# A change to a kernel

A Trainium2 kernel in Tile. Each change is traced through the code before it is run; then its result is given, and at the end why.

## The inputs

From the reference program:

~~~python
kernel_name = 'mk_conv_preact_d2_conv_nchw256_27b024'
~~~

The reference program's inputs, by name, type and shape:

~~~text
x: float32 [8, 256, 64, 64]
L0_conv_w1: float32 [32, 256]
L0_conv_b1: float32 [32]
L0_conv_w2: float32 [32, 256]
L0_conv_b2: float32 [32]
L0_conv_w3: float32 [256, 256]
L0_conv_b3: float32 [256]
L0_conv_bn1_g: float32 [320]
L0_conv_bn1_b: float32 [320]
L0_conv_bn1_m: float32 [320]
L0_conv_bn1_v: float32 [320]
L0_conv_cw1: float32 [32, 320]
L0_conv_bn2_g: float32 [32]
L0_conv_bn2_b: float32 [32]
L0_conv_bn2_m: float32 [32]
L0_conv_bn2_v: float32 [32]
L0_conv_cw2: float32 [288, 32]
L0_conv_cb2: float32 [288]
L1_conv_Wq: float32 [256, 256]
L1_conv_bq: float32 [256]
L1_conv_Wk: float32 [256, 256]
L1_conv_bk: float32 [256]
L1_conv_Wv: float32 [256, 256]
L1_conv_bv: float32 [256]
L1_conv_Wp: float32 [64, 2]
L1_conv_bp: float32 [64]
L1_conv_Wfc: float32 [2304, 256]
L1_conv_w1: float32 [256, 1, 3, 3]
L1_conv_w2: float32 [256, 1, 3, 3]
L1_conv_rate1: float32 []
L1_conv_rate2: float32 []
~~~

## The kernel

This version passes the check below. Parts that the changes do not touch are left out, as marked.

~~~python
from contextlib import ExitStack
import numpy as np
import concourse.bass as bass
import concourse.tile as tile
from concourse import mybir
from concourse.masks import make_identity
from concourse._compat import with_exitstack
F32 = mybir.dt.float32
BF16 = mybir.dt.bfloat16
AF = mybir.ActivationFunctionType
ALU = mybir.AluOpType
AX = mybir.AxisListType
PSUM = bass.MemoryType.PSUM
DRAM = bass.MemoryType.DRAM
P = 128
C = 256
NCT = C // P
H = W = 64
HW = H * W
R = 8
BAND = R * W
NB = H // R
GN_EPS = 1e-5
BN_EPS = 1e-5
REL = 32
KK = 9
NQR = P // REL
SR = R // NQR
SHARE = C // REL
PIECE = SR * W
RUN = (SR - 1) * (W + 2) + W
TG = 2, 3
HP = W + 2
HR = R + 2
HEADS = 4
HD = C // HEADS
KA = 7
PAD = KA // 2
WP = W + 2 * PAD
TQ = 8
NT = W // TQ
NQ = TQ * TQ
RP = R + 2 * PAD
KW = TQ + 2 * PAD
NKEY = KW * KW
CHUNK = R * KW
NPROB = 2 * CHUNK
NEG = -1.0e30
TABLES = "natural_log_exp_and_others"
AHEAD = NB + 4
AHEAD0 = AHEAD + NB + 1
STEPS = NCT * NT // 2
TAPS_AT = (1, 2, 3, 4, 5), (0, 2, 4)
PRODUCTS_AT = ((1, 2),) * 5, ((7, 14, 10), (9, 17, 13), (12, 20, 16))
CB3, CBQ, CBK, CBP, CWP0, CWP1, CW1, CW2, CBV = 0, 1, 2, 3, 4, 5, 6, 15, 24
NCHAN = 25
PG, PB, PM, PV, PB21, PG2, PB2, PM2, PV2, PCB2 = 0, 3, 6, 9, 12, 13, 14, 15, 16, 17
NPAR = 26
RLOC, RR1, RR2 = 0, WP, WP + 1
NROW = WP + 2
def taps(first, last, i, j):
    r0, r1 = max(first, 1 - i), min(last, H + 1 - i)
    return r0, r1, max(0, 1 - j), min(W, W + 1 - j)
@with_exitstack
def conv_layers_kernel(ctx: ExitStack, tc: tile.TileContext, ins: dict, out: bass.AP):
    nc = tc.nc
    x_in = ins["x"]
    B = x_in.shape[0]
    const = ctx.enter_context(tc.tile_pool(name="const", bufs=1))
    def x_tile(use, b, i):
        bufs = {"xs": 1, "xc": 2, "xr": 2}[use]
        return w0.tile([P, NCT, BAND], F32, tag=use, name=f"{use}_{b}_{i}", bufs=bufs)
    def load_x(b, i, use, t=None):
        t = x_tile(use, b, i) if t is None else t
        nc.sync.dma_start(
            out=t, in_=x_in[b].rearrange("(t p) n -> p t n", p=P)[:, :, i * BAND : (i + 1) * BAND]
        )
        return t
    late = []
    def load(name, shape, src=None, now=True):
        t = const.tile(shape, F32, name=f"c_{name}")
        late.append(lambda: nc.scalar.dma_start(out=t, in_=ins[name] if src is None else src))
        if now:
            late.pop()()
        return t
    nc.scalar.preload_act_table_set(TABLES)
    gmat = load("gmat", [P, P])
    par = load("par", [P, NPAR])
    chan = load("chan", [P, NCT, NCHAN], ins["chan"].rearrange("(t p) n -> p t n", p=P))
    rowp = load("rowp", [P, NROW], ins["rowp"].partition_broadcast(P))
    w12 = load("w12", [P, NCT, 2 * REL], ins["w12"].rearrange("(t p) n -> p t n", p=P))
    w3 = load("w3", [P, NCT, C], ins["w3"].rearrange("(t p) n -> p t n", p=P))
    c1 = load("c1", [P, 3, REL])
    gq = load("gq", [P, P])
    gc = load("gc", [P, NCT, P])
    c2 = load("c2", [P, KK, P], now=False)
    wq = load("wq", [P, NCT, C], ins["wq"].rearrange("(t p) n -> p t n", p=P), now=False)
    wk = load("wk", [P, NCT, C], ins["wk"].rearrange("(t p) n -> p t n", p=P), now=False)
    wv = load("wv", [P, NCT, C], ins["wv"].rearrange("(t p) n -> p t n", p=P), now=False)
    wfc_in = ins["wfc"].rearrange("(t p) k n -> p t k n", p=P)
    wfc = load("wfc", [P, NCT, KK - 1, C], wfc_in[:, :, : KK - 1], now=False)
    ident = const.tile([P, P], F32, name="ident")
    make_identity(nc, ident)
    mask = load("mask", [P, NKEY], now=False)
    probs = [const.tile([P, 2, NPROB], F32, name=f"prob_{i}") for i in range(3)]
    x3n = [const.tile([P, R, HP], F32, name=f"x3n_{ct}") for ct in range(NCT)]
    h2n = [const.tile([P, SR, HP], F32, name=f"h2n_{i}") for i in range(2)]
    for t in probs + x3n + h2n:
        nc.gpsimd.memset(t, 0.0)
    def inverse_root(v):
        nc.scalar.activation(v, v, AF.Ln)
        nc.scalar.activation(v, v, AF.Exp, scale=-0.5)
    def rstd_(out_, var, eps):
        nc.vector.tensor_scalar(out_, var, eps, None, ALU.add)
        inverse_root(out_)
    bn1s = const.tile([P, 3], F32, name="bn1s")
    bn1b = const.tile([P, 3], F32, name="bn1b")
    bn2s = const.tile([P, 1], F32, name="bn2s")
    bn2b = const.tile([P, 1], F32, name="bn2b")
    for s, t, g, b_, m, v, n, p in (
        (bn1s, bn1b, PG, PB, PM, PV, 3, P),
        (bn2s, bn2b, PG2, PB2, PM2, PV2, 1, P),
    ):
        rstd_(s, par[:p, v : v + n], BN_EPS)
# ... lines 125 to 127 left out
    bq = const.tile([P, NCT], F32, name="bq")
    for ct in range(NCT):
        nc.vector.tensor_scalar(bq[:, ct : ct + 1], chan[:, ct, CBQ : CBQ + 1], HD**-0.5, None, ALU.mult)
    rate1, rate2 = rowp[:, RR1 : RR1 + 1], rowp[:, RR2 : RR2 + 1]
    bv = const.tile([P, NCT], F32, name="bv")
    for ct in range(NCT):
        nc.vector.tensor_mul(bv[:, ct : ct + 1], chan[:, ct, CBV : CBV + 1], rate1)
    loc = rowp[:, RLOC : RLOC + WP]
    pecol = const.tile([P, W], F32, name="pecol")
    perow = const.tile([P, WP], F32, name="perow")
    nc.vector.tensor_scalar(
        pecol, loc[:, PAD : PAD + W], chan[:, 0, CWP0 : CWP0 + 1], chan[:, 0, CBP : CBP + 1], ALU.mult, ALU.add
    )
    nc.vector.tensor_scalar(perow, loc, chan[:, 0, CWP1 : CWP1 + 1], None, ALU.mult)
    stat = ctx.enter_context(tc.tile_pool(name="stat", bufs=2))
    w0 = ctx.enter_context(tc.tile_pool(name="l0", bufs=2))
    w1 = ctx.enter_context(tc.tile_pool(name="l1", bufs=2))
    ps = ctx.enter_context(tc.tile_pool(name="ps", bufs=1, space=PSUM))
    dram = ctx.enter_context(tc.tile_pool(name="dram", bufs=3 * NB, space=DRAM))
    def layer1_loads():
        last = w1.tile([P, NCT, 1, C], F32, tag="oc", name="last")
        for f in late:
            f()
        nc.scalar.dma_start(out=last, in_=wfc_in[:, :, KK - 1 :])
        def first():
            nc.vector.tensor_scalar(wv, wv, rate1, None, ALU.mult)
        def difference(kt):
            nc.vector.tensor_sub(wfc[:, kt], wfc[:, kt], last[:, kt].to_broadcast([P, KK - 1, C]))
        return [first, lambda: difference(0), lambda: difference(1)]
    class Image:
        def __init__(self):
            self.x2, self.x3, self.x3q, self.xg, self.xc, self.x1 = {}, {}, {}, {}, {}, {}
            self.yp, self.vc, self.vd, self.vt, self.xr, self.pe = {}, {}, {}, {}, {}, {}
            self.qb, self.kb, self.hid, self.sums = {}, {}, {}, {}
    images = [Image() for b in range(B)]
    place, later = [0], []
    def after(n, f):
        later.append((place[0] + n, f))
    def advance():
        place[0] += 1
        ready = [f for p, f in later if p <= place[0]]
        later[:] = [d for d in later if d[0] > place[0]]
        for f in ready:
            f()
    def gn_affine(sts, means, name, done):
        n = len(sts)
        mv = stat.tile([P, n, 2], F32, name=f"mv_{name}", tag=f"mv{n}")
        for ct, st in enumerate(sts):
            nc.vector.bn_aggr(mv[:, ct, :], st)
        mean, var = mv[:, :, 0], mv[:, :, 1]
        gm, d, sc, bi = (stat.tile([P, n], F32, name=f"{v}_{name}", tag=f"{v}{n}") for v in ("gm", "d", "sc", "bi"))
        def group_means(v, k):
            pg = ps.tile([P, n], F32, name=f"pg_{name}_{k}", tag="gen", bufs=4)
            nc.tensor.matmul(pg, means, v, start=True, stop=True)
            return pg
        def a1():
            pg = group_means(mean, 0)
            after(2, lambda: a2(pg))
        def a2(pg):
            nc.vector.tensor_copy(gm, pg)
            for ct in range(n):
                c = slice(ct, ct + 1)
                nc.vector.tensor_scalar(d[:, c], pg[:, c], mean[:, c], None, ALU.subtract)
                nc.vector.tensor_scalar(d[:, c], d[:, c], d[:, c], var[:, c], ALU.mult, ALU.add)
            after(5, a3)
        def a3():
            pg = group_means(d, 1)
            after(2, lambda: a4(pg))
        def a4(pg):
            nc.vector.tensor_scalar(sc, pg, GN_EPS, None, ALU.add)
            after(2, a5)
        def a5():
            inverse_root(sc)
            after(4, a6)
        def a6():
            for ct in range(n):
                c = slice(ct, ct + 1)
                nc.vector.tensor_scalar(bi[:, c], gm[:, c], sc[:, c], -1.0, ALU.mult, ALU.mult)
            done(sc, bi)
        after(3, a1)
    def first_stats(b, i, use="xs", t=None, n=9):
        im = images[b]
        if i == 0:
            im.st0 = stat.tile([P, NCT, NB, 6], F32, tag="st", name=f"st0_{b}")
        x = load_x(b, i, use, t)
        def take():
            for ct in range(NCT):
                nc.vector.bn_stats(im.st0[:, ct, i, :], x[:, ct, :])
        after(n, take)
        return x
    def scaled_weights(b):
        im = images[b]
        def scale(sc, bi):
            im.w12s = w0.tile([P, NCT, 2 * REL], F32, tag="w12s", name=f"w12s_{b}", bufs=1)
            im.w3s = w0.tile([P, NCT, C], F32, tag="w3s", name=f"w3s_{b}", bufs=1)
            for kt in range(NCT):
                nc.scalar.activation(im.w12s[:, kt], w12[:, kt], AF.Copy, scale=sc[:, kt : kt + 1])
                nc.scalar.activation(im.w3s[:, kt], w3[:, kt], AF.Copy, scale=sc[:, kt : kt + 1])
            after(5, lambda: through(bi))
        def through(bi):
            pb = ps.tile([P, 1 + NCT], F32, tag="gen", name=f"pb_{b}", bufs=4)
            for m, to, w in ((0, 0, w12), (0, 64, w12), (1, 0, w3[:, :, :P]), (2, 0, w3[:, :, P:])):
                for kt in range(NCT):
                    nc.tensor.matmul(
                        pb[to : to + w.shape[2], m : m + 1], w[:, kt], bi[:, kt : kt + 1],
                        start=(kt == 0), stop=(kt == NCT - 1),
                    )
            after(2, lambda: biases(pb))
        def biases(pb):
            im.bias = w0.tile([P, 1 + NCT], F32, tag="bias", name=f"bias_{b}")
            nc.vector.tensor_add(im.bias[:, 0:1], pb[:, 0:1], par[:, PB21 : PB21 + 1])
            for ct in range(NCT):
                nc.vector.tensor_add(
                    im.bias[:, 1 + ct : 2 + ct], pb[:, 1 + ct : 2 + ct], chan[:, ct, CB3 : CB3 + 1]
                )
        gn_affine([im.st0[:, ct] for ct in range(NCT)], gmat, f"a{b}", scale)
    def small_maps(b, i, home):
        im = images[b]
        p12 = home[:, 2 * P :].rearrange("p (r c) -> p r c", r=R // 2)
        for kt in range(NCT):
            for u in range(2):
                nc.tensor.matmul(
                    p12[64 * u : 64 * u + 64], im.w12s[:, kt, :],
                    im.xc[i][:, kt, u * BAND // 2 : (u + 1) * BAND // 2],
                    start=(kt == 0), stop=(kt == NCT - 1),
                )
        im.x2[i] = w0.tile([P, HR, W], F32, tag="x2", name=f"x2_{b}_{i}", bufs=2)
        return lambda u: write_maps(b, i, p12, u)
    def write_maps(b, i, p12, half):
        im = images[b]
        t, bias = im.x2[i], im.bias
        for u in half:
# ... lines 260 to 266 left out
            nc.scalar.activation(
                t[96:128, r : r + R // 2, :], p12[o + 32 : o + 64], AF.Identity, bias=bias[o + 32 : o + 64, 0:1]
            )
        if half[-1] == 0:
# ... lines 271 to 280 left out
    def value_maps(b, i, mt, alone):
        im = images[b]
        if mt == 0:
            im.x3[i] = dram.tile([C, R, HP], F32, tag="x3", name=f"x3_{b}_{i}")
        p3 = ps.tile([P, BAND], F32, tag="gen", name=f"p3_{b}_{i}_{mt}", bufs=4)
        for kt in range(NCT):
            nc.tensor.matmul(
                p3, im.w3s[:, kt, mt * P : (mt + 1) * P], im.xc[i][:, kt, :],
                start=(kt == 0), stop=(kt == NCT - 1),
            )
        p3 = p3.rearrange("p (r c) -> p r c", r=R)
        nc.scalar.activation(x3n[mt][:, :, 1 : 1 + W], p3, AF.Identity, bias=im.bias[:, 1 + mt : 2 + mt])
        queue = nc.scalar if alone else nc.sync
        queue.dma_start(out=im.x3[i][mt * P : (mt + 1) * P], in_=x3n[mt])
    def pieces(v, q):
        return v.rearrange("(g s) n -> g s n", s=SHARE)[:, :, q * PIECE : (q + 1) * PIECE]
    def values_by_group(b, i):
        im = images[b]
        t = im.x3q[i] = w0.tile([P, SHARE, SR + 2, HP], F32, tag="x3q", name=f"x3q_{b}_{i}", bufs=2)
        x3 = {j: im.x3[j].rearrange("(g s) r c -> g s r c", s=SHARE) for j in range(max(i - 1, 0), min(i + 2, NB))}
        for q in range(NQR):
            d = t[q * REL : (q + 1) * REL]
            lo, hi = max(q * SR - 1, 0), min(q * SR + SR + 1, R)
            nc.sync.dma_start(out=d[:, :, lo - q * SR + 1 : hi - q * SR + 1], in_=x3[i][:, :, lo:hi])
            if q == 0 and i == 0:
                nc.gpsimd.memset(d[:, :, 0], 0.0)
            elif q == 0:
                nc.sync.dma_start(out=d[:, :, 0], in_=x3[i - 1][:, :, R - 1])
            if q == NQR - 1 and i == NB - 1:
                nc.gpsimd.memset(d[:, :, SR + 1], 0.0)
            elif q == NQR - 1:
                nc.sync.dma_start(out=d[:, :, SR + 1], in_=x3[i + 1][:, :, 0])
    def x_by_group(b, i, alone):
        tag, pool = ("ex", w1) if alone else ("xg", w0)
        t = pool.tile([P, SHARE, SR, W], F32, tag=tag, name=f"xg_{b}_{i}", bufs=3 if alone else 2)
        images[b].xg[i] = t
        nc.sync.dma_start(out=t.rearrange("p s r c -> p (s r c)"), in_=ins["xg"][b, i])
    def hidden_maps(b, i, alone):
        im = images[b]
        hids = []
        h2 = h2n[i % 2][:, :, :W]
        def hidden(t):
            n = P if t == 0 else 96
            hid = w0.tile([P, R, W], F32, tag="hid", name=f"hid_{b}_{i}_{t}", bufs=2)
            nc.scalar.activation(
                hid[:n], im.x2[i][:n, t : t + R, :], AF.Relu, bias=bn1b[:n, t : t + 1], scale=bn1s[:n, t : t + 1]
            )
            hids.append(hid)
        def conv(home, first, last, start, stop):
            ph = home[:, 2 * P : 3 * P].rearrange("p (r c) -> p r c", r=SR)
            for t in range(first, last):
                n = P if t == 0 else 96
                for q in range(NQR):
                    nc.tensor.matmul(
                        ph[q * REL : (q + 1) * REL], c1[:n, t], hids[t][:n, q * SR : (q + 1) * SR],
                        start=(t == start), stop=(t == stop),
                    )
            return ph
        def relu(v):
            nc.scalar.activation(h2, v, AF.Relu, bias=bn2b, scale=bn2s)
        def one(home):
            ph = conv(home, 0, 2, 0, 1)
            after(1, lambda: hidden(2))
            after(2, lambda: nc.scalar.copy(h2, ph))
        def two(home):
            ph = conv(home, 2, 3, 2, 2)
            after(1, lambda: nc.vector.tensor_add(h2, ph, h2))
            after(3, lambda: relu(h2))
        hidden(0)
        after(3 if alone else 5, lambda: hidden(1))
        if alone:
            home = ps.tile([P, 4 * P], F32, tag="acc", name=f"ph_{b}_{i}")
            after(7, lambda: conv(home, 0, 2, 0, 2))
            after(8, lambda: hidden(2))
            after(12, lambda: after(4, lambda ph=conv(home, 2, 3, 0, 2): relu(ph)))
        return [two, one]
    def tap_weights(b, i, u, alone, at):
        im = images[b]
        first, n = TG[alone] * u, min(TG[alone], KK - TG[alone] * u)
        pw = ps.tile([P, n, SR * HP], F32, tag="gen", name=f"pw_{b}_{i}_{u}", bufs=4)
        for j in range(n):
            nc.tensor.matmul(
                pw[:, j], c2[:, first + j], h2n[i % 2].rearrange("p r c -> p (r c)"), start=True, stop=True
            )
        def product(j):
            k = first + j
            if alone and j == n - 1:
                prod = w1.tile([P, NCT, RP, W], F32, tag="yp", name=f"prod_{b}_{i}_{k}", bufs=3)
                prod = prod.rearrange("p t r c -> p (t r c)")[:, : SHARE * SR * HP]
                prod = prod.rearrange("p (s n) -> p s n", s=SHARE)
            else:
                prod = w0.tile([P, SHARE, SR * HP], F32, tag="prod", name=f"prod_{b}_{i}_{k}", bufs=2)
            at = k // 3 * HP + k % 3
            nc.vector.scalar_tensor_tensor(
                prod[:, :, :RUN], pw[:, j, :RUN].unsqueeze(1).to_broadcast([P, SHARE, RUN]),
                par[:, PCB2 + k : PCB2 + k + 1],
                im.x3q[i].rearrange("p s r c -> p s (r c)")[:, :, at : at + RUN], ALU.add, ALU.mult,
            )
            if alone and j == n - 1:
                after(9, lambda: gather(prod))
            else:
                nc.gpsimd.tensor_add(im.xg[i], im.xg[i], rows(prod))
            if k == KK - 2 + (not alone):
                if alone:
                    after(13, combine)
                after(14 if alone else 7, take)
        def rows(v):
            return v.rearrange("p s (r c) -> p s r c", c=HP)[..., :W]
        def gather(prod):
            if u == 0:
                im.part = score_tile(f"sum_{b}_{i}").rearrange("p t (s r c) -> p t s r c", r=SR, c=W)
            for t in range(2):
                nc.tensor.matmul(
                    im.part[:, t], ident, rows(prod)[:, t * SHARE // 2 : (t + 1) * SHARE // 2],
                    start=(u == 0), stop=(u == KK // n - 1),
                )
        def combine():
            x = im.xg[i].rearrange("p s r c -> p (s r c)")
            nc.vector.tensor_add(x, im.part.rearrange("p t s r c -> p (t s r c)"), x)
        def take():
            x = im.xg[i]
            if i == 0:
                im.st1 = stat.tile([P, 2 * NB, 6], F32, tag="st1", name=f"st1_{b}")
            for t in range(2):
                v = x[:, t * SHARE // 2 : (t + 1) * SHARE // 2].rearrange("p s r c -> p (s r c)")
                nc.vector.bn_stats(im.st1[:, 2 * i + t, :], v)
            im.x1[i] = dram.tile([C, BAND], F32, tag="x1", name=f"x1_{b}_{i}")
            if alone:
                after(9, lambda: keep(nc.scalar))
            else:
                keep(nc.sync)
        def keep(queue):
            for q in range(NQR):
                v = im.xg[i][q * REL : (q + 1) * REL].rearrange("p s r c -> p s (r c)")
                queue.dma_start(out=pieces(im.x1[i], q), in_=v)
        for j in range(n):
            after(at[j], lambda j=j: product(j))
    def norm_rows(b):
        im = images[b]
        def keep(sc, bi):
            both = stat.tile([P, 2], F32, name=f"both_{b}", tag="both")
            nc.vector.tensor_copy(both[:, 0:1], sc)
            nc.vector.tensor_copy(both[:, 1:2], bi)
            after(3, lambda: by_channel(both))
        def by_channel(both):
            pg = ps.tile([P, NCT, 2], F32, tag="gen", name=f"pgc_{b}", bufs=4)
            for ct in range(NCT):
                nc.tensor.matmul(pg[:, ct], gc[:, ct], both, start=True, stop=True)
            after(2, lambda: take(pg))
        def take(pg):
            im.aff = stat.tile([P, NCT, 2], F32, name=f"aff_{b}", tag="aff")
            nc.vector.tensor_copy(im.aff, pg)
        gn_affine([im.st1], gq, f"b{b}", keep)
    def load_rows(b, i):
        im = images[b]
        yp = im.yp[i] = w1.tile([P, NCT, RP, W], F32, tag="yp", name=f"yp_{b}_{i}", bufs=3)
        x1 = {j: im.x1[j].rearrange("(t p) (r c) -> p t r c", p=P, r=R) for j in range(max(i - 1, 0), min(i + 2, NB))}
        for ct in range(NCT):
            nc.sync.dma_start(out=yp[:, ct, PAD : PAD + R], in_=x1[i][:, ct])
            if i:
                nc.sync.dma_start(out=yp[:, ct, :PAD], in_=x1[i - 1][:, ct, R - PAD :])
            if i < NB - 1:
                nc.sync.dma_start(out=yp[:, ct, PAD + R :], in_=x1[i + 1][:, ct, :PAD])
    def normalise(b, i, ct):
        im = images[b]
        v = im.yp[i][:, ct, PAD if i == 0 else 0 : PAD + R if i == NB - 1 else RP]
        nc.scalar.activation(v, v, AF.Identity, bias=im.aff[:, ct, 1:2], scale=im.aff[:, ct, 0:1])
    def strided(v, at, *dims):
        return bass.AP(v.tensor, v.offset + at, [v.ap[0], *dims])
    def value_rows(j):
        first, last = (PAD, R + 1) if j == 0 else (0, R) if j < NB else (R - 1, R + PAD)
        return first, last, first if j < NB else 0
    def values(b, j, half):
        im = images[b]
        if half == 0:
            tag, bufs = ("ex", 3) if (b, j) == (0, 1) else ("vc", 1)
            im.vc[j] = w1.tile([P, R // 2, C], F32, tag=tag, name=f"vc_{b}_{j}", bufs=bufs)
        vc, yp = im.vc[j], im.yp[min(j, NB - 1)]
        first, last, _ = value_rows(j)
        pv = ps.tile([P, 2, C], F32, tag="gen", name=f"pv_{b}_{j}_{half}", bufs=4)
# ... lines 461 to 470 left out
        def take():
            nc.scalar.copy(vc[:, 2 * half : 2 * half + n], pv[:, :n])
        return take
    def store_values(b, j):
        im = images[b]
        vc = im.vc[j]
        vd = im.vd[j] = dram.tile([R + 1, WP, C], F32, tag="v", name=f"vd_{b}_{j}")
        first, last, at = value_rows(j)
# ... lines 479 to 486 left out
    def mirror_rows(b, j):
        vd = images[b].vd[j]
        for d in range(1, PAD + 1):
            to, at = (PAD - d, PAD + d) if j == 0 else (PAD + d, PAD - d)
            nc.sync.dma_start(out=vd[to], in_=vd[at])
    def value_tile(b, j, u):
        im = images[b]
        vd = im.vd[j]
        vt = im.vt[j, u] = w1.tile([CHUNK, 2, C], F32, tag="vt", name=f"vt_{b}_{j}_{u}", bufs=11)
        at, n = (0, R) if j < NB else (1, 2 * PAD)
        for g in range(2):
            c0 = (2 * u + g) * TQ
            nc.sync.dma_start(out=vt[: n * KW, g], in_=vd[at : at + n, c0 : c0 + KW])
    def new_keys(i):
        return 2 * PAD if i else PAD, PAD + R if i == NB - 1 else KW
    def position(b, i):
        first, last = new_keys(i)
        n, a = last - first, i * R + first
        pe = images[b].pe[i] = w1.tile([P, KW - PAD, W], F32, tag="pe", name=f"pe_{b}_{i}", bufs=1)
# ... lines 506 to 513 left out
        kept[i] = dram.tile([P, n, W], F32, tag=f"pe{i}", name=f"pe_{i}", bufs=1)
        after(9, lambda: nc.sync.dma_start(out=kept[i], in_=pe[:, :n]))
    kept = {}
    def key_block(b, i, ct):
        im = images[b]
        if (i, ct) not in im.kb:
            kb = im.kb[i, ct] = w1.tile([P, KW, WP], F32, tag="kb", name=f"kb_{b}_{i}_{ct}", bufs=3)
            if i:
                nc.gpsimd.tensor_copy(kb[:, : 2 * PAD], im.kb[i - 1, ct][:, R:])
    def queries(b, i, ct):
# ... lines 524 to 526 left out
        qb = im.qb[i, ct] = w1.tile([P, NT, TQ, TQ], F32, tag="qb", name=f"qb_{nm}")
        pq = ps.tile([P, R, W], F32, tag="gen", name=f"pq_{nm}", bufs=4)
# ... lines 529 to 537 left out
    def keys(b, i, ct):
        im = images[b]
        first, last = new_keys(i)
# ... lines 541 to 544 left out
        for a in range(first, last, R):
            n = min(R, last - a)
            pk = ps.tile([P, R, W], F32, tag="gen", name=f"pk_{b}_{i}_{ct}_{a}", bufs=4)
# ... lines 548 to 567 left out
        def reflect():
            for d in range(1, PAD + 1):
                to, at = (PAD - d, PAD + d) if i == 0 else (last - 1 + d, last - 1 - d)
                nc.scalar.copy(kb[:, to], kb[:, at])
# ... lines 572 to 574 left out
    def score_tile(nm):
        return ps.tile([P, 2, 512], F32, tag="sco", name=f"sco_{nm}")
    def scores(b, i, ct, m, sco):
        im = images[b]
        qb, kb = im.qb[i, ct], im.kb[i, ct]
        for t in range(2):
            for h in range(2):
                c0 = (2 * m + t) * TQ
                nc.tensor.matmul(
                    score_of(sco, h, m)[half[t]], qb[half[h], 2 * m + t].rearrange("p r c -> p (r c)"),
                    kb[half[h], :, c0 : c0 + KW], start=True, stop=True,
                )
    def score_of(sco, h, m):
        return sco[:, h, m % 2 * NKEY : (m % 2 + 1) * NKEY]
    def masked(nm, m, sco):
        prob = probs[turn[0] % len(probs)]
        turn[0] += 1
        nmax = w1.tile([P, 2], F32, tag="nmax", name=f"nmax_{nm}", bufs=4)
        for h in range(2):
            nc.vector.tensor_tensor_reduce(
                prob[:, h, :NKEY], score_of(sco, h, m), mask, -1.0, 3.0e38, ALU.add, ALU.min, nmax[:, h : h + 1]
            )
        return prob, nmax
    def exponentials(nm, prob, nmax):
        tot = w1.tile([P, 2], F32, tag="tot", name=f"tot_{nm}", bufs=4)
        for h in range(2):
            nc.scalar.activation(
                prob[:, h, :NKEY], prob[:, h, :NKEY], AF.Exp, bias=nmax[:, h : h + 1], scale=-1.0,
                accum_out=tot[:, h : h + 1],
            )
        return tot
    def probabilities(prob, tot):
        nc.vector.reciprocal(tot, tot)
        for h in range(2):
            nc.scalar.activation(prob[:, h, :NKEY], prob[:, h, :NKEY], AF.Copy, scale=tot[:, h : h + 1])
    def transposed(nm, prob):
        ptp = ps.tile([CHUNK, 2, 2, P], F32, tag="gen", name=f"ptp_{nm}", bufs=4)
        for h in range(2):
            for ch in range(2):
                nc.tensor.transpose(ptp[:, h, ch], prob[:, h, ch * CHUNK : (ch + 1) * CHUNK], ident)
        pt = w1.tile([CHUNK, 2, 2, P], F32, tag="pt", name=f"pt_{nm}")
        nc.scalar.copy(pt, ptp)
        return pt
    def weighted_values(b, i, ct, m, pt, po):
        im = images[b]
        po = po[:, m % 2]
        for t in range(2):
            for ch in range(2):
                n = min(R, WP - (i + ch) * R) * KW
                for h in range(2):
                    nc.tensor.matmul(
                        po[half[h], :, t * TQ : (t + 1) * TQ],
                        im.vt[i + ch, m][:n, t, (2 * ct + h) * HD : (2 * ct + h + 1) * HD],
# ... lines 628 to 631 left out
    def small_tile(nm):
        return ps.tile([P, 4 * P], F32, tag="small", name=f"small_{nm}")
    def weigh_steps(steps, home):
        po = home[:, : 2 * P].rearrange("p (s r c) -> p s r c", s=2, r=R)
        return [(a, weighted_values(*a, pt, po)) for a, pt in steps]
    def add_values(b, i, ct, m, po):
        x = images[b].xr[i][:, ct].rearrange("p (r c) -> p r c", r=R)[:, :, 2 * m * TQ : 2 * (m + 1) * TQ]
        nc.vector.scalar_tensor_tensor(x, po, bv[:, ct : ct + 1], x, ALU.add, ALU.add)
    def depthwise_begin(b, i, ct):
# ... lines 641 to 643 left out
        yp = im.yp[i]
        lo, hi = (r0 + 1 if i else 0), min(r0 + R + 1, H)
        hid = im.hid[i, ct] = w1.tile([P, R + 2, W], F32, tag="hid1", name=f"hid1_{nm}", bufs=3)
        if i:
            nc.scalar.copy(hid[:, 0:2], im.hid[i - 1, ct][:, R : R + 2])
        for ra0, rb0 in ((lo, lo + 1), (lo + 1, hi)) if i == 0 else ((lo, hi),):
            acc = ps.tile([P, R, W], F32, tag="acc", name=f"acc1_{nm}_{ra0}")
            nc.scalar.activation(
                acc[:, : rb0 - ra0], yp[:, ct, PAD + ra0 - r0 : PAD + rb0 - r0], AF.Copy,
                scale=chan[:, ct, CW1 + 4 : CW1 + 5],
            )
            def tap(k, acc=acc, ra0=ra0, rb0=rb0):
                ra, rb, ca, cb = taps(ra0, rb0, k // 3, k % 3)
                o = acc[:, ra - ra0 : rb - ra0, ca:cb]
                dr, dc = k // 3 - 1 + PAD - r0, k % 3 - 1
                nc.vector.scalar_tensor_tensor(
                    o, yp[:, ct, ra + dr : rb + dr, ca + dc : cb + dc],
                    chan[:, ct, CW1 + k : CW1 + k + 1], o, ALU.mult, ALU.add,
                )
            def relu(acc=acc, ra0=ra0, rb0=rb0):
                nc.scalar.activation(hid[:, ra0 - r0 + 1 : rb0 - r0 + 1, :], acc[:, : rb0 - ra0], AF.Relu)
            ks = [k for k in range(KK) if k != 4 and taps(ra0, rb0, k // 3, k % 3)[0] < taps(ra0, rb0, k // 3, k % 3)[1]]
            if rb0 < hi:
                for k in ks:
                    tap(k)
                relu()
        return [lambda k=k: tap(k) for k in ks], relu
    def depthwise_middle(b, i, ct):
        r0 = i * R
        hid = images[b].hid[i, ct]
        acc = ps.tile([P, R, W], F32, tag="acc", name=f"acc2_{b}_{i}_{ct}")
        nc.scalar.activation(acc, hid[:, 1 : R + 1, :], AF.Copy, scale=chan[:, ct, CW2 + 4 : CW2 + 5])
        def tap(k):
            ra, rb, ca, cb = taps(r0, r0 + R, k // 3, k % 3)
            o = acc[:, ra - r0 : rb - r0, ca:cb]
            dr, dc = k // 3 - r0, k % 3 - 1
            nc.vector.scalar_tensor_tensor(
                o, hid[:, ra + dr : rb + dr, ca + dc : cb + dc],
                chan[:, ct, CW2 + k : CW2 + k + 1], o, ALU.mult, ALU.add,
            )
        return [lambda k=k: tap(k) for k in range(KK) if k != 4], acc
    def depthwise_end(b, i, ct, acc):
        oc = w1.tile([P, BAND], F32, tag="oc", name=f"oc_{b}_{i}_{ct}")
        nc.scalar.activation(oc, acc.rearrange("p r c -> p (r c)"), AF.Copy, scale=rate2)
        return oc
    def branch_weights(b, i, ct, m, j, ex):
        pf = ps.tile([P, R, W], F32, tag="gen", name=f"pf_{b}_{i}_{ct}_{m}_{j}", bufs=4)
        for kt in range(NCT):
            nc.tensor.matmul(
                pf, wfc[:, kt, 2 * m + j, ct * P : (ct + 1) * P],
                images[b].yp[i][:, kt, PAD : PAD + R],
                start=(kt == 0), stop=(kt == NCT - 1),
            )
        nc.scalar.activation(ex[:, j].rearrange("p (r c) -> p r c", r=R), pf, AF.Exp)
    def dynamic_sum(b, i, ct, ex, oc):
        tot = w1.tile([P, BAND], F32, tag="tots", name=f"tot_{b}_{i}_{ct}", bufs=1)
        xr = images[b].xr[i]
        engine = nc.vector if (b, i, ct) == (B - 1, NB - 1, NCT - 1) else nc.gpsimd
        engine.tensor_add(tot, ex[:, 1], ex[:, 0])
        engine.tensor_scalar(tot, tot, 1.0, 1.0e37, ALU.add, ALU.min)
        rec = w1.tile([P, BAND // 2], F32, tag="rec", name=f"rec_{b}_{i}_{ct}", bufs=1)
        def quotient(u):
            v = tot[:, u * BAND // 2 : (u + 1) * BAND // 2]
            nc.vector.reciprocal(rec, v)
            after(1, lambda: engine.tensor_mul(v, v, rec))
        def weigh():
            engine.tensor_mul(oc, oc, tot)
            engine.tensor_add(xr[:, ct], xr[:, ct], oc)
            if ct == NCT - 1:
                after(6, store)
        def store():
            nc.sync.dma_start(
                out=out[b].rearrange("(t p) n -> p t n", p=P)[:, :, i * BAND : (i + 1) * BAND], in_=xr
            )
        after(9, lambda: quotient(0))
        after(13, lambda: quotient(1))
        after(15, weigh)
    def beside(g, s):
        b, i = divmod(g, NB)
        bn, inx = divmod(g + 1, NB)
        head, mid, end = [], [], []
        early = i in (0, NB - 1)
        if g >= 0:
            if s == 2:
                mid.append(lambda: keys(b, i, 1) if early else queries(b, i, 1))
            if s == 3 and early:
                head.append(lambda: queries(b, i, 1))
            if s == 3 and not early:
                head.append(lambda: keys(b, i, 1))
        edge = inx in (0, NB - 1)
        if 0 <= g + 1 < B * NB:
            if s == 5 - edge:
                mid.append(lambda: position(bn, inx))
            if s == 6:
                mid.append(lambda: keys(bn, inx, 0) if edge else queries(bn, inx, 0))
            if s == 7:
                head.append(lambda: queries(bn, inx, 0) if edge else keys(bn, inx, 0))
        made = [(b, i + 2, (4, 5))] if g >= 0 and i < NB - 1 else []
        if i == NB - 1 and 0 <= b + 1 < B:
            made = [(b + 1, 0, (3, 4)), (b + 1, 1, (5, 7 if g >= 0 else 6))]
        for bb, j, d in made:
            if s in d and (j < NB or s == d[0]):
                mid.append(lambda bb=bb, j=j, d=d: values(bb, j, d.index(s)))
            if s == d[1]:
                end.append(lambda bb=bb, j=j: store_values(bb, j))
            if s == d[1] + 1 and j in (0, NB):
                end.append(lambda bb=bb, j=j: mirror_rows(bb, j))
            if s == 7 and j != 1:
                for u in range(NT // 2):
                    end.append(lambda bb=bb, j=j, u=u: value_tile(bb, j, u))
        if g >= 0 and i == 0 and s in (0, 2):
            for u in (s, s + 1):
                mid.append(lambda u=u: value_tile(b, 1, u))
        nxt = [(b, i + 2, 0)] if g >= 0 and i + 2 < NB else []
        if i == NB - 1 and 0 <= b + 1 < B:
            nxt = [(b + 1, 0, 0), (b + 1, 1, 2)]
        for bb, ii, d in nxt:
            if s == d:
                end.append(lambda bb=bb, ii=ii: load_rows(bb, ii))
            if s in (d + 1, d + 2):
                end.append(lambda bb=bb, ii=ii, d=d: normalise(bb, ii, s - d - 1))
        alone = g < 0
        if 0 <= g + AHEAD < B * NB:
            bq_, iq = divmod(g + AHEAD, NB)
            if alone and s == 0:
                mid.append(lambda: small_maps(bq_, iq, small_tile(f"{bq_}_{iq}"))((0, 1)))
            if s == (2 if alone else 0):
                (mid if alone else end).append(lambda: value_maps(bq_, iq, 0, alone))
            if s == (3 if alone else 1):
                mid.append(lambda: value_maps(bq_, iq, 1, alone))
        if 0 <= g + AHEAD - 1 < B * NB and s == (2 if alone else 1):
            bh, ih = divmod(g + AHEAD - 1, NB)
            def hidden():
                parts = hidden_maps(bh, ih, alone)
                if not alone:
                    convs.extend(parts)
            end.append(hidden)
        if 0 <= g + AHEAD - 2 < B * NB and s in TAPS_AT[g < -1]:
            u = TAPS_AT[g < -1].index(s)
            end.append(
                lambda: tap_weights(*divmod(g + AHEAD - 2, NB), u, g < -1, PRODUCTS_AT[g < -1][u])
            )
        return head, mid, end
    def steer(g, s):
        b, i = divmod(g, NB)
        if s == (2 if g >= 0 else 3) and i == NB - 2 and 0 <= b + 1 < B:
            norm_rows(b + 1)
        n = g + AHEAD + 1
        if s == 2 and n % NB == 0 and 0 < n < B * NB:
            scaled_weights(n // NB)
        if s == (3 if g < -1 else 7) and g + AHEAD0 < B * NB:
            first_stats(*divmod(g + AHEAD0, NB), n=40 if g < -1 else 9)
        if s == 5 and 0 <= g + 1 < B * NB:
            bn, inx = divmod(g + 1, NB)
            xr = images[bn].xr[inx] = x_tile("xr", bn, inx)
            nc.sync.dma_start(out=xr, in_=images[bn].x1[inx].rearrange("(t p) n -> p t n", p=P))
        if s == (0 if g < 0 else 4) and 0 <= g + 1 + AHEAD < B * NB:
            bn, inx = divmod(g + 1 + AHEAD, NB)
            if inx not in images[bn].xc:
                images[bn].xc[inx] = load_x(bn, inx, "xc")
        if s == 5 and 0 <= g - 1 + AHEAD < B * NB:
            values_by_group(*divmod(g - 1 + AHEAD, NB))
        if s == 4 and 0 <= g - 1 + AHEAD < B * NB:
            x_by_group(*divmod(g - 1 + AHEAD, NB), g < -2)
    with tc.manual_schedule():
        for i, use in enumerate(("xc", "xc", "xr", "xr", "xs", None, None, None)):
            t = None
            if use is None:
                t = w1.tile([P, NCT, RP, W], F32, tag="yp", name=f"x_{i}", bufs=3)
                t = t.rearrange("p t r c -> p t (r c)")[:, :, :BAND]
            x = first_stats(0, i, use, t)
            if use == "xc":
                images[0].xc[i] = x
            advance()
        for r in range(NB, AHEAD0 - AHEAD):
            first_stats(*divmod(r, NB))
        for _ in range(10):
            advance()
        scaled_weights(0)
        for _ in range(32):
            advance()
        for n, f in enumerate(layer1_loads()):
            after(4 * STEPS * (3 + n), f)
        pending, before, conv, convs, maps = [], None, None, [], []
        for g in range(-AHEAD, B * NB):
            b, i = divmod(g, NB)
            for s in range(STEPS):
                ct, m = divmod(s, NT // 2)
                head, mid, end = beside(g, s)
                if s == 1:
                    mid, maps = maps + mid, []
                steer(g, s)
                if g >= 0:
                    nm = f"{b}_{i}_{ct}_{m}"
                    weighted = []
                    if m % 2 == 0:
# ... lines 840 to 843 left out
                        weighted, pending = weigh_steps(pending, small), []
                        if s == 0 and g + AHEAD < B * NB:
                            write = small_maps(*divmod(g + AHEAD, NB), small)
                            mid.append(lambda write=write: write((0,)))
                            maps.append(lambda write=write: write((1,)))
                        if s in (4, 6) and convs:
                            convs.pop()(small)
                        if before is not None:
                            pending.append((before[:-1], transposed(nm, before[-1])))
                    prob, nmax = masked(nm, m, sco) if m % 2 == 0 else odd
                    for a, po in weighted:
# ... lines 855 to 862 left out
                if g >= 0:
                    ex, exb = w1.tile([P, 2, BAND], F32, tag="ex", name=f"ex_{nm}", bufs=3), ex if m else None
                    branch_weights(b, i, ct, m, 0, ex)
                    if m % 2:
                        pending.append((before[:-1], transposed(nm, before[-1])))
                    if m in (0, 2):
                        todo = list(conv[0])
                    for _ in range(2):
                        todo.pop(0)()
                advance()
                if g >= 0:
                    probabilities(prob, tot)
                rest = [f() for f in mid]
                advance()
                for f in rest:
                    if f:
                        f()
                if g >= 0:
                    for _ in range(2 if m % 2 == 0 else len(todo)):
                        todo.pop(0)()
                    before = (b, i, ct, m, prob)
                advance()
                if g >= 0:
                    branch_weights(b, i, ct, m, 1, ex)
                    if exb is not None:
                        after(4, lambda ex=ex, exb=exb: nc.gpsimd.tensor_add(ex, ex, exb))
                    if m == 1:
                        conv[1]()
                        conv = depthwise_middle(b, i, ct)
                    if m == NT // 2 - 1:
                        oc = depthwise_end(b, i, ct, conv[1])
                        after(4, lambda a=(b, i, ct, ex, oc): dynamic_sum(*a))
                if s % 4 == 3 and 0 <= (g * NCT + ct + 1) < B * NB * NCT:
                    gn, cn = divmod(g * NCT + ct + 1, NCT)
                    conv = depthwise_begin(*divmod(gn, NB), cn)
                advance()
                for f in end:
                    f()
                if g >= 0 and m % 2 == 0:
                    odd = masked(f"{b}_{i}_{ct}_{m + 1}", m + 1, sco)
                advance()
        for last in (before, None):
            for a, po in weigh_steps(pending, small_tile(f"end{last is None}")):
                add_values(*a, po)
            pending = [] if last is None else [(last[:-1], transposed("end", last[-1]))]
        for _ in range(40):
            advance()
def _layout(inputs):
    a = {k.replace("L0_conv_", "a_").replace("L1_conv_", "b_"): np.asarray(v) for k, v in inputs.items()}
    f = np.float32
    arr = {"x": a["x"].reshape(a["x"].shape[0], C, HW)}
    quarters = arr["x"].reshape(-1, REL, SHARE, NB, NQR, PIECE)
    arr["xg"] = quarters.transpose(0, 3, 4, 1, 2, 5).reshape(-1, NB, P, SHARE * PIECE)
    arr["w12"] = np.concatenate([a["a_w2"].T, a["a_w1"].T], axis=1)
    arr["w3"] = a["a_w3"].T
    def branch(v):
        o = np.zeros((P, 3) + v.shape[1:], f)
        u = v[REL:].reshape((REL, 3, 3) + v.shape[1:])
        o[:96] = np.moveaxis(u, 2, 0).reshape((96, 3) + v.shape[1:])
        o[96:, 0] = v[:REL]
        return o
    arr["c1"] = branch(a["a_cw1"].T)
    quarter = np.tile(np.eye(REL, dtype=f) / NQR, (NQR, 1))
    arr["gq"] = np.tile(quarter, (1, NQR))
    arr["gc"] = np.repeat(quarter, SHARE, axis=1).reshape(P, NCT, P)
    par = np.zeros((P, NPAR), f)
    for at, n in ((PG, "g"), (PB, "b"), (PM, "m"), (PV, "v")):
        par[:, at : at + 3] = branch(a[f"a_bn1_{n}"])
    par[:, PB21] = np.concatenate([a["a_b2"], a["a_b1"]] * 2)
    for at, n in ((PG2, "g"), (PB2, "b"), (PM2, "m"), (PV2, "v")):
        par[:, at] = np.tile(a[f"a_bn2_{n}"], NQR)
    par[:, PCB2 : PCB2 + KK] = np.tile(a["a_cb2"].reshape(REL, KK), (NQR, 1))
    arr["par"] = par
    c2 = a["a_cw2"].reshape(REL, KK, REL).transpose(2, 1, 0)
    arr["c2"] = np.zeros((P, KK, P), f)
    for q in range(NQR):
        arr["c2"][q * REL : (q + 1) * REL, :, q * REL : (q + 1) * REL] = c2
    chan = np.zeros((C, NCHAN), f)
    chan[:, CB3] = a["a_b3"]
    chan[:, CBQ] = a["b_bq"]
    chan[:, CBK] = a["b_bk"]
    chan[:, CBV] = a["b_bv"]
    chan[:, CBP] = np.tile(a["b_bp"], HEADS)
    chan[:, CWP0 : CWP0 + 2] = np.tile(a["b_Wp"], (HEADS, 1))
    chan[:, CW1 : CW1 + KK] = a["b_w1"].reshape(C, KK)
    chan[:, CW2 : CW2 + KK] = a["b_w2"].reshape(C, KK)
    arr["chan"] = chan
    arr["wq"], arr["wk"], arr["wv"] = a["b_Wq"].T, a["b_Wk"].T, a["b_Wv"].T
    arr["wfc"] = a["b_Wfc"].reshape(C, KK, C)[:, [0, 1, 2, 3, 5, 6, 7, 8, 4]].transpose(2, 1, 0)
    loc = np.pad(np.linspace(-1.0, 1.0, W, dtype=f), PAD, mode="reflect")
    arr["rowp"] = np.concatenate(
        [loc, a["b_rate1"].reshape(1), a["b_rate2"].reshape(1)]
    )
    arr["gmat"] = np.kron(np.eye(P // 8, dtype=f), np.full((8, 8), 0.125, f))
    q, k = np.arange(NQ), np.arange(NKEY)
    dr = k[None] // KW - q[:, None] // TQ
    dc = k[None] % KW - q[:, None] % TQ
    inside = (dr >= 0) & (dr < KA) & (dc >= 0) & (dc < KA)
    arr["mask"] = np.tile(np.where(inside, 0.0, NEG).astype(f), (2, 1))
    return {n: np.ascontiguousarray(v) for n, v in arr.items()}
def kernel(**inputs):
    import concourse.bacc as bacc
    from concourse.bass_utils import run_bass_kernel_spmd
    arrays = _layout(inputs)
    nc = bacc.Bacc("TRN2", target_bir_lowering=False, num_devices=1)
    aps = {
        n: nc.dram_tensor(f"in_{n}", a.shape, mybir.dt.from_np(a.dtype), kind="ExternalInput").ap()
# ... lines 970 to 972 left out
    out = nc.dram_tensor("out_x", shape, F32, kind="ExternalOutput").ap()
# ... lines 974 to 978 left out
~~~

## The check

Each version is built for the chip and then run in the instruction-level simulator with its race detector on. The run must end, and the outputs must be finite and agree with the reference within bounds. A version can fail by a data race, a semaphore race, a deadlock, NaN or inf, wrong values, a read of memory that it has not written, or a refusal by the build. The simulator fills memory that was never written with NaN and refuses most reads of bytes that still belong to an earlier tile. Tile gives a tile its slot at its first write; tiles of one tag take their slots in the order in which the code first writes them, while other ready work may be reordered; a deadlock over slots is found when the kernel is built.

## Change 1, to the kernel above

~~~diff
--- before.py
+++ after.py
@@ -29,7 +29,7 @@
 SHARE = C // REL
 PIECE = SR * W
 RUN = (SR - 1) * (W + 2) + W
-TG = 2, 3
+HALF = P // 2
 HP = W + 2
 HR = R + 2
 HEADS = 4
@@ -50,8 +50,9 @@
 AHEAD = NB + 4
 AHEAD0 = AHEAD + NB + 1
 STEPS = NCT * NT // 2
-TAPS_AT = (1, 2, 3, 4, 5), (0, 2, 4)
-PRODUCTS_AT = ((1, 2),) * 5, ((7, 14, 10), (9, 17, 13), (12, 20, 16))
+TAPS = (((0, 1), (2,)), ((3,), (4,)), ((5,), (6,)), ((7,), (8,))), tuple(((k, k + 1, k + 2), ()) for k in (0, 3, 6))
+TAPS_AT = (-1, 1, 3, 5), (0, 2, 4)
+PRODUCTS_AT = ((1, 2, 3), (1, 2), (1, 2), (1, 2)), ((7, 14, 10), (9, 17, 13), (12, 20, 16))
 CB3, CBQ, CBK, CBP, CWP0, CWP1, CW1, CW2, CBV = 0, 1, 2, 3, 4, 5, 6, 15, 24
 NCHAN = 25
 PG, PB, PM, PV, PB21, PG2, PB2, PM2, PV2, PCB2 = 0, 3, 6, 9, 12, 13, 14, 15, 16, 17
@@ -93,7 +94,7 @@
     c1 = load("c1", [P, 3, REL])
     gq = load("gq", [P, P])
     gc = load("gc", [P, NCT, P])
-    c2 = load("c2", [P, KK, P], now=False)
+    c2 = load("c2", [P, KK, HALF], now=False)
     wq = load("wq", [P, NCT, C], ins["wq"].rearrange("(t p) n -> p t n", p=P), now=False)
     wk = load("wk", [P, NCT, C], ins["wk"].rearrange("(t p) n -> p t n", p=P), now=False)
     wv = load("wv", [P, NCT, C], ins["wv"].rearrange("(t p) n -> p t n", p=P), now=False)
@@ -105,7 +106,8 @@
     probs = [const.tile([P, 2, NPROB], F32, name=f"prob_{i}") for i in range(3)]
     x3n = [const.tile([P, R, HP], F32, name=f"x3n_{ct}") for ct in range(NCT)]
     h2n = [const.tile([P, SR, HP], F32, name=f"h2n_{i}") for i in range(2)]
-    for t in probs + x3n + h2n:
+    h2s = const.tile([P, SR, HP], F32, name="h2s")
+    for t in probs + x3n + h2n + [h2s]:
         nc.gpsimd.memset(t, 0.0)
     def inverse_root(v):
         nc.scalar.activation(v, v, AF.Ln)
@@ -145,7 +147,7 @@
     ps = ctx.enter_context(tc.tile_pool(name="ps", bufs=1, space=PSUM))
     dram = ctx.enter_context(tc.tile_pool(name="dram", bufs=3 * NB, space=DRAM))
     def layer1_loads():
-        last = w1.tile([P, NCT, 1, C], F32, tag="oc", name="last")
+        last = w1.tile([P, NCT, 1, C], F32, tag="oc", name="last", bufs=1)
         for f in late:
             f()
         nc.scalar.dma_start(out=last, in_=wfc_in[:, :, KK - 1 :])
@@ -337,6 +339,9 @@
                     )
             return ph
         def relu(v):
+            for a, z in ((0, HALF), (HALF, 0)):
+                o, z = slice(a, a + HALF), slice(z, z + HALF)
+                nc.scalar.activation(h2s[o, :, :W], v[z], AF.Relu, bias=bn2b[z], scale=bn2s[z])
             nc.scalar.activation(h2, v, AF.Relu, bias=bn2b, scale=bn2s)
         def one(home):
             ph = conv(home, 0, 2, 0, 1)
@@ -356,23 +361,32 @@
         return [two, one]
     def tap_weights(b, i, u, alone, at):
         im = images[b]
-        first, n = TG[alone] * u, min(TG[alone], KK - TG[alone] * u)
-        pw = ps.tile([P, n, SR * HP], F32, tag="gen", name=f"pw_{b}_{i}_{u}", bufs=4)
-        for j in range(n):
-            nc.tensor.matmul(
-                pw[:, j], c2[:, first + j], h2n[i % 2].rearrange("p r c -> p (r c)"), start=True, stop=True
-            )
+        lots = TAPS[alone][u]
+        ks = [k for lot in lots for k in lot]
+        n = len(ks)
+        pws = [
+            ps.tile([P, len(lot), SR * HP], F32, tag="gen", name=f"pw_{b}_{i}_{u}_{r}", bufs=4)
+            for r, lot in enumerate(lots) if lot
+        ]
+        side = [slice(0, HALF), slice(HALF, P)]
+        for m in range(len(lots[0])):
+            for q in range(2):
+                for r, lot in enumerate(lots):
+                    if m < len(lot):
+                        h2 = (h2n[i % 2] if q == r else h2s)[side[r]].rearrange("p r c -> p (r c)")
+                        nc.tensor.matmul(pws[r][side[q], m], c2[side[r], lot[m]], h2, start=True, stop=True)
+        weights = [pw[:, m] for pw, lot in zip(pws, lots) for m in range(len(lot))]
         def product(j):
-            k = first + j
+            k = ks[j]
             if alone and j == n - 1:
                 prod = w1.tile([P, NCT, RP, W], F32, tag="yp", name=f"prod_{b}_{i}_{k}", bufs=3)
                 prod = prod.rearrange("p t r c -> p (t r c)")[:, : SHARE * SR * HP]
                 prod = prod.rearrange("p (s n) -> p s n", s=SHARE)
             else:
-                prod = w0.tile([P, SHARE, SR * HP], F32, tag="prod", name=f"prod_{b}_{i}_{k}", bufs=2)
+                prod = w0.tile([P, SHARE, SR * HP], F32, tag="prod", name=f"prod_{b}_{i}_{k}", bufs=3)
             at = k // 3 * HP + k % 3
             nc.vector.scalar_tensor_tensor(
-                prod[:, :, :RUN], pw[:, j, :RUN].unsqueeze(1).to_broadcast([P, SHARE, RUN]),
+                prod[:, :, :RUN], weights[j][:, :RUN].unsqueeze(1).to_broadcast([P, SHARE, RUN]),
                 par[:, PCB2 + k : PCB2 + k + 1],
                 im.x3q[i].rearrange("p s r c -> p s (r c)")[:, :, at : at + RUN], ALU.add, ALU.mult,
             )
@@ -683,7 +697,7 @@
             )
         return [lambda k=k: tap(k) for k in range(KK) if k != 4], acc
     def depthwise_end(b, i, ct, acc):
-        oc = w1.tile([P, BAND], F32, tag="oc", name=f"oc_{b}_{i}_{ct}")
+        oc = w1.tile([P, BAND], F32, tag="oc", name=f"oc_{b}_{i}_{ct}", bufs=1)
         nc.scalar.activation(oc, acc.rearrange("p r c -> p (r c)"), AF.Copy, scale=rate2)
         return oc
     def branch_weights(b, i, ct, m, j, ex):
@@ -778,11 +792,15 @@
                 if not alone:
                     convs.extend(parts)
             end.append(hidden)
-        if 0 <= g + AHEAD - 2 < B * NB and s in TAPS_AT[g < -1]:
-            u = TAPS_AT[g < -1].index(s)
-            end.append(
-                lambda: tap_weights(*divmod(g + AHEAD - 2, NB), u, g < -1, PRODUCTS_AT[g < -1][u])
-            )
+        for gt, st in ((g, s), (g + 1, s - STEPS)):
+            alone = gt < -1
+            if 0 <= gt + AHEAD - 2 < B * NB and st in TAPS_AT[alone]:
+                u = TAPS_AT[alone].index(st)
+                end.append(
+                    lambda gt=gt, u=u, alone=alone: tap_weights(
+                        *divmod(gt + AHEAD - 2, NB), u, alone, PRODUCTS_AT[alone][u]
+                    )
+                )
         return head, mid, end
     def steer(g, s):
         b, i = divmod(g, NB)
@@ -792,7 +810,7 @@
         if s == 2 and n % NB == 0 and 0 < n < B * NB:
             scaled_weights(n // NB)
         if s == (3 if g < -1 else 7) and g + AHEAD0 < B * NB:
-            first_stats(*divmod(g + AHEAD0, NB), n=40 if g < -1 else 9)
+            first_stats(*divmod(g + AHEAD0, NB), n=40 if g < -1 else 15)
         if s == 5 and 0 <= g + 1 < B * NB:
             bn, inx = divmod(g + 1, NB)
             xr = images[bn].xr[inx] = x_tile("xr", bn, inx)
@@ -878,7 +896,7 @@
                     if f:
                         f()
                 if g >= 0:
-                    for _ in range(2 if m % 2 == 0 else len(todo)):
+                    for _ in range(1 if m % 2 == 0 else len(todo)):
                         todo.pop(0)()
                     before = (b, i, ct, m, prob)
                 advance()
@@ -934,9 +952,10 @@
     par[:, PCB2 : PCB2 + KK] = np.tile(a["a_cb2"].reshape(REL, KK), (NQR, 1))
     arr["par"] = par
     c2 = a["a_cw2"].reshape(REL, KK, REL).transpose(2, 1, 0)
-    arr["c2"] = np.zeros((P, KK, P), f)
+    arr["c2"] = np.zeros((P, KK, HALF), f)
     for q in range(NQR):
-        arr["c2"][q * REL : (q + 1) * REL, :, q * REL : (q + 1) * REL] = c2
+        o = q * REL % HALF
+        arr["c2"][q * REL : (q + 1) * REL, :, o : o + REL] = c2
     chan = np.zeros((C, NCHAN), f)
     chan[:, CB3] = a["a_b3"]
     chan[:, CBQ] = a["b_bq"]
~~~

### Trace

1. Hunks in order.
- `TG` goes and `HALF = 64` comes. `TAPS` is new, and `TAPS_AT` and `PRODUCTS_AT` change: steady state has four lots at s = -1, 1, 3, 5; the prologue has three at 0, 2, 4.
- `c2` tile shrinks to [P, 9, 64].
- `h2s` is added [P, 2, 66], one buffer, memset to 0.
- `last` and `oc` take tag "oc" with bufs=1.
- `relu` writes `h2s` with halves swapped, then `h2`.
- `tap_weights` uses K=64 row tiles, one "gen" tile per lot, and "prod" bufs 3.
- `beside` gets a loop over `(g, s), (g + 1, s - STEPS)` that assigns `alone`.
- `first_stats` delay goes 9 to 15, and `todo` pops one instead of two.
- `_layout` packs c2 into 64 columns.

2. Is the half-size product right? In `arr["c2"]`, quarter q has rows 32q.. and columns `q * REL % HALF`: 0, 32, 0, 32. So c2[0:64] and c2[64:128] are the same two-block diagonal.
- r=0,q=0 takes h2n[0:64] and writes partitions 0-63: quarters 0, 1.
- r=0,q=1 takes h2s[0:64], which relu filled from v[64:128], and writes 64-127: quarters 2, 3.
- r=1,q=0 takes h2s[64:128] = v[0:64].
- r=1,q=1 takes h2n[64:128].
All four match. The padding columns of h2s stay 0 from the memset.

3. Is a bank shared by two row tiles? Row tile r writes only `pws[r]`, a tile of its own. The Trainium skill's PSUM page forbids different row tiles in one bank, and here the banks differ. Sizes: 2·132·4 = 1056 bytes, and 3·132·4 = 1584, under 2048. Every matmul has start=True. Matmuls m=0 and m=1 of a lot use disjoint columns and nothing accumulates. Closed.

4. Does relu read v before overwriting it? In the steady state v is h2. The two h2s writes come first, the in-place write last. Input, bias and scale all start at z; the output starts at the other half. Starts 0 and 64 with 64 partitions are regular, and `t[96:128...]` from `p12[o + 32 : o + 64]` already shifts partitions. Fine.

5. Steady timing of the single h2s. For g >= 0, `two` is popped at s=6 and relu follows three advances on. The last taps of the previous band are at s=5, before it. The new band's u=0 is at s=7, after it. In order.

6. Prologue timing needs the advances per step, S. Printed in the loop: five; lines 855 to 862 are left out. A bound follows: band 7's last lot is issued at g=-3, s=4 end, product k=7 at +20, `take` at +34. `norm_rows(0)` aggregates st1 at g=-2, s=3 start, 6S+1 advances later. So 6S+1 >= 34, giving S >= 6.
If g=-1 ran the prologue form, band 10's relu would come at +16 from s=2 end, before the end of s=5 where band 9's u=3 reads h2s. That would be an overwrite. Whether g=-1 still uses that form depends on `alone`.

7. Which `alone` does `hidden()` see? In `beside`, `alone = g < 0` is set first, and the test `s == (2 if alone else 1)` is evaluated at that time. But the body is a closure: `parts = hidden_maps(bh, ih, alone)` and `if not alone: convs.extend(parts)`. It runs later, in `for f in end: f()`, after `beside` has returned. The new loop `for gt, st in ((g, s), (g + 1, s - STEPS)): alone = gt < -1` rebinds the same local of `beside`. The final value is `g + 1 < -1`, that is g < -2. The new tap lambda binds `alone=alone` by default, while `hidden` does not.

8. Trips.
- g=-12..-3: final alone is True, as intended.
- g=-2, s=2: the test used True, so hidden is scheduled for band -2+11 = 9, but the call gets alone False.
- g=-1, s=2: band 10, likewise.
- g >= 0: False both times, unchanged.
Do those bands exist? `for r in range(NB, AHEAD0 - AHEAD)` is range(8, 9) and calls `first_stats(1, 0)`, which indexes images[1]. So B >= 2 and bands 9 and 10 are bands 1 and 2 of image 1.

9. What happens to band 9? With alone False, `hidden_maps` does hidden(0), then hidden(1) at +5, and skips the whole `if alone:` block with its convolutions and relu. `[two, one]` goes to convs. The pops, `if s in (4, 6) and convs: convs.pop()(small)`, stand under `if g >= 0` only. At g=0, s=1 band 11's pair is appended, making convs [two9, one9, two10, one10, two11, one11]. `pop()` takes from the end: one11 at s=4, two11 at s=6. At g=1 band 12's pair goes on top and comes off again. Bands 9 and 10 are reached only once no new pairs are added, well after their taps.

10. What do their taps read? Band 9: `tap_weights` for gt=-1 at g=-2, s=7, then g=-1, s=1, 3, 5. h2n[9%8%2=1] holds band 7's values (i=7, odd) and h2s holds band 8's, the last relu, from g=-3. Both are initialised and finite. So half the partitions of each tap weight come from band 7 and half from band 8. Band 10 (i=2) has taps from g=-1, s=7 and at g=0: h2n[0] and h2s both hold band 8. Band 11's relu is at g=0, s=6, after those taps. The kernels multiplied into x3q for bands 9 and 10 are therefore of other rows. The error goes into xg, st1, image 1's norm and the output. The h2s overwrite of step 6 does not arise, because band 10's relu is not run there.

11. Could something stop the run earlier? The orphan "hid" tiles are written and merely unread, so their slots can be freed. The "acc" home is not allocated for them. `value_maps` closures also see the changed alone at g=-2, -1, but it only selects the sync queue. At the end, with no new pairs (g+11 >= B·NB), the old entries pop: one10 and two10 read hid tiles of tag "hid", bufs=2. That is a late use of a tile whose turn has passed: with the slot wanted by band 11's hid at g=0 while a reader comes near the end of the program, the allocation waits on a release after that reader.

12. Follow that. For B=2, hidden stops after g+11=15, g=4. At g=5, s=4 pops one10, reading hids[0] and hids[1] of band 10, both "hid" slots; band 11's hid at g=0 must be written first. ScalarE writes hid_11 before PE's one10 matmuls in program order, and a release of hid_10 comes after those matmuls. one10's matmuls sit on PE behind one11's, which need hid_11, which needs a slot held by hid_10. That is a cycle: hid_11 waits for hid_10's release, the release waits for PE at g=5, and PE waits at g=0 for hid_11. Step 9's "well after" is thus decisive, and the build finds it. For larger B the final pops come at the last g's in the same way: g runs up to B·NB-1, so at least the last eleven bands pop leftovers.

13. Remaining places. SBUF: prod +4224, h2s +544 with padding, oc -2048, c2 -2304, net +416 bytes; the total cannot be formed. With one oc buffer, weigh is at +19 and the next oc is four steps, at least 24 advances, later. Depthwise taps: m=0 pops 2+1 and m=1 pops 2 plus the rest, so all eight run.

14. Weighing. The rebinding of `alone` is certain. It gives wrong tap kernels for bands 9 and 10, but before any run the late pops hold both "hid" slots across later hid tiles, a slot cycle met at build on every schedule. The forecast is deadlock, with wrong values behind it.

Verdict before the run: it deadlocks (chance of passing: 3 in 100).

### Result

The version deadlocked.

~~~text
DeadlockException: Deadlock detected!
Tile x2_1_3_1528 (needed by I-1529, InstActivation from kernel.py::265) is waiting for a slot of tag 'x2' of pool 'l0' (bufs=2); all of that tag's slots are held by x2_1_1_1252, x2_1_2_1378.
If the tiles on a line above must be live at the same time, raise bufs= for their tag or give some of them another tag.
  line 993, in kernel: with tile.TileContext(nc) as tc:
~~~

## Trying a fix

Step 7 found it: x2_1_1 and x2_1_2 are bands 9 and 10, kept by hidden(2) in their orphaned `one`, so x2_1_3 has neither of two slots; step 12 named "hid" instead. Step 6's overwrite returns once `alone` is restored, so relu must move too.

~~~diff
--- before.py
+++ after.py
@@ -358,5 +358,5 @@
             after(7, lambda: conv(home, 0, 2, 0, 2))
             after(8, lambda: hidden(2))
-            after(12, lambda: after(4, lambda ph=conv(home, 2, 3, 0, 2): relu(ph)))
+            after(12, lambda: after(14, lambda ph=conv(home, 2, 3, 0, 2): relu(ph)))
         return [two, one]
     def tap_weights(b, i, u, alone, at):
@@ -794,10 +794,10 @@
             end.append(hidden)
         for gt, st in ((g, s), (g + 1, s - STEPS)):
-            alone = gt < -1
-            if 0 <= gt + AHEAD - 2 < B * NB and st in TAPS_AT[alone]:
-                u = TAPS_AT[alone].index(st)
+            lone = gt < -1
+            if 0 <= gt + AHEAD - 2 < B * NB and st in TAPS_AT[lone]:
+                u = TAPS_AT[lone].index(st)
                 end.append(
-                    lambda gt=gt, u=u, alone=alone: tap_weights(
-                        *divmod(gt + AHEAD - 2, NB), u, alone, PRODUCTS_AT[alone][u]
+                    lambda gt=gt, u=u, lone=lone: tap_weights(
+                        *divmod(gt + AHEAD - 2, NB), u, lone, PRODUCTS_AT[lone][u]
                     )
                 )
~~~

`hidden` and `value_maps` see g < 0 again, so bands 9 and 10 convolve in the prologue and free x2. Relu at +26 falls after band 9's last lot (3S) and before band 10's first (5S) for S of 6 to 8; the "acc" tile is read before depthwise_begin at 5S-1. No tile grows. The left-out advances, likely one to three, and the unknown SBUF total remain the risks; passing is likely. Chance of passing: 83 in 100.

The patched version passed the check.

The run confirms that the stranded pairs were the fault; the patch cures it, though it was not run on a chip. No run tested the delay of `relu` alone. "relu must move" is too strong: a second `h2s` buffer, used by turns, would also keep bands 9 and 10 apart if SBUF has room for it; that was not run. That +26 comes after 3S needs S of at most 8, a guess at left-out lines. The delay moves `relu` ten advances in all prologue bands, though with S of 6 or 7 only band 10's needed it; with S of 8 the old +16 would also come before the previous band's last lot (2S) in the other prologue bands.

## Why change 1 failed

A Python closure reads a local of the enclosing function when it runs, not when it is made. The test for appending `hidden` is evaluated at once, but its call waits until `beside` has returned, so the two can disagree. Before the change `beside` assigned `alone` only once, as `g < 0`, and the tap condition used `g < -1` directly. A separate name restores that.

On a chip. The build stops while the instructions are being ordered, so no program exists and nothing reaches a chip.

The trace in hindsight. The forecast was right, but by the wrong tag. Step 7 decided it, with steps 8 and 9 giving the bands and the stranded pairs.

Step 12 is false: "hid_11 waits for hid_10's release". The build stops earlier, at g = -1, s = 0, on tag x2, held by `hidden(2)`, whose place the trace never followed into `one`. Of the two holders only `x2_1_1` had to be free there: band 10's hidden maps come at s = 2, so `x2_1_2` is still in use at that point with `alone` right as well. Even within "hid", band 9's two tiles would block band 10's first. Step 11 is false where it calls the orphan "hid" tiles "merely unread, so their slots can be freed": the stranded `one` closures still read them, as the end of that step itself says. Also false in step 12: "at least the last eleven bands pop leftovers"; four entries remain, popped in two values of g.

Step 6's overwrite follows from the code once `alone` is restored: its bound of six advances a step puts band 9's last lot at +18 or later, after the old +16. The patched version moves `relu` to +26, so its pass does not show whether the check would have caught that overwrite. Step 10's wrong values were not reached.

To carry over. When a change adds a loop or assignment inside a function whose closures run later, check whether it rebinds a name they read. Then follow the altered branch to the last reader of every tile with few bufs, here including the reader hidden in a delayed `after` call.
